# A change to a kernel

A Trainium2 kernel in raw Bass. Each change is traced through the code before it is run; then its result is given, and at the end why.

## The inputs

From the reference program:

~~~python
kernel_name = 'mk_seq_preln_d4_jaxref_r8_86aeb6'
~~~

The reference program's inputs, by name, type and shape:

~~~text
L0_attn_x: float32 [8, 256, 128]
L0_attn_Wq: float32 [128, 128]
L0_attn_bq: float32 [128]
L0_attn_Wk: float32 [128, 128]
L0_attn_bk: float32 [128]
L0_attn_Wv: float32 [128, 128]
L0_attn_bv: float32 [128]
L0_attn_Wo: float32 [128, 128]
L0_attn_bo: float32 [128]
L0_ffn_w1: float32 [2048, 128]
L0_ffn_v1: float32 [2048, 128]
L0_ffn_w2: float32 [2048, 128]
L0_ffn_router_w: float32 [8, 128]
L1_attn_Wqkv: float32 [384, 128]
L1_attn_Wproj: float32 [128, 128]
L1_attn_bproj: float32 [128]
L1_ffn_Wqkv: float32 [6, 128, 3072]
L1_ffn_q_scale: float32 [6, 64]
L1_ffn_k_scale: float32 [6, 64]
L1_ffn_Wo: float32 [6, 1024, 128]
L1_ffn_ln_g: float32 [6, 128]
L1_ffn_ln_b: float32 [6, 128]
L1_ffn_W1: float32 [6, 128, 682]
L1_ffn_b1: float32 [6, 682]
L1_ffn_W2: float32 [6, 341, 128]
L1_ffn_b2: float32 [6, 128]
L2_attn_wq: float32 [128, 128]
L2_attn_wk: float32 [128, 128]
L2_attn_wv: float32 [128, 128]
L2_ffn_Wqkv: float32 [6, 128, 3072]
L2_ffn_q_scale: float32 [6, 64]
L2_ffn_k_scale: float32 [6, 64]
L2_ffn_Wo: float32 [6, 1024, 128]
L2_ffn_ln_g: float32 [6, 128]
L2_ffn_ln_b: float32 [6, 128]
L2_ffn_W1: float32 [6, 128, 682]
L2_ffn_b1: float32 [6, 682]
L2_ffn_W2: float32 [6, 341, 128]
L2_ffn_b2: float32 [6, 128]
L3_attn_W_DQ: float32 [64, 8]
L3_attn_W_UQ: float32 [8, 64]
L3_attn_W_DKV: float32 [128, 8]
L3_attn_W_UKV: float32 [16, 128]
L3_attn_W_QR: float32 [64, 8]
L3_attn_W_KR: float32 [64, 8]
L3_attn_W_O: float32 [8, 8]
L3_attn_q_norm_w: float32 [8]
L3_attn_k_norm_w: float32 [8]
L3_ffn_ln1_g: float32 [128]
L3_ffn_ln1_b: float32 [128]
L3_ffn_ln2_g: float32 [128]
L3_ffn_ln2_b: float32 [128]
L3_ffn_wq: float32 [128, 128]
L3_ffn_bq: float32 [128]
L3_ffn_wk: float32 [128, 128]
L3_ffn_bk: float32 [128]
L3_ffn_wv: float32 [128, 128]
L3_ffn_bv: float32 [128]
L3_ffn_wo: float32 [128, 128]
L3_ffn_bo: float32 [128]
L3_ffn_gate_w: float32 [128, 8]
L3_ffn_gate_b: float32 [8]
L3_ffn_w1: float32 [8, 128, 512]
L3_ffn_b1: float32 [8, 512]
L3_ffn_w2: float32 [8, 512, 128]
L3_ffn_b2: float32 [8, 128]
~~~

## The kernel

This version passes the check below. Parts that the changes do not touch are left out, as marked.

~~~python
import concourse.bass as bass
from concourse import mybir
from contextlib import ExitStack
F32 = mybir.dt.float32
I32 = mybir.dt.int32
BF16 = mybir.dt.bfloat16
ALU = mybir.AluOpType
ACT = mybir.ActivationFunctionType
AX = mybir.AxisListType.X
P = 128
B, S, D = 8, 256, 128
HALVES = S // P
ROW = S * D // P
# ... lines 14 to 26 left out
def row(b, n=ROW, at=0):
    return bass.ds(b * n + at, n if at == 0 else n)
def half(b, t):
    return bass.ds(b * ROW + t * D, D)
class Steps:
    def __init__(self, eng, sem, turn, per_turn):
        self.eng, self.sem, self.turn, self.per_turn, self.n = eng, sem, turn, per_turn, 0
# ... lines 34 to 39 left out
class Shared:
    def __init__(self, sem):
        self.sem, self.kept, self.turns = sem, {}, {}
    def take(self, stage, names, turns):
        if stage not in self.kept:
            self.kept[stage], self.turns[stage] = [self.sem(stage + "_" + n) for n in names], 0
        before = self.turns[stage]
        self.turns[stage] += turns
        return self.kept[stage], before
class Chip:
    pass
def allocate(nc, ctx):
    c = Chip()
    def sb(name, shape, dt=F32):
        return ctx.enter_context(nc.sbuf_tensor(name, shape, dt))
    c.X = sb("X", [P, B * ROW])
    c.Y = sb("Y", [P, B * ROW])
    c.ident = sb("ident", [P, P])
    c.identb = sb("identb", [P, P], BF16)
    c.causal = sb("causal", [P, P], BF16)
    c.bands = sb("bands", [P, 2 * P + WINDOW], BF16)
    c.shift = sb("shift", [P, P])
    c.carry = sb("carry", [P, P])
    c.headmask = sb("headmask", [P, P])
    c.headcol = sb("headcol", [P, NH])
    c.iota8 = sb("iota8", [P, HALVES, EXPERTS])
    c.neg_half = sb("neg_half", [P, 64])
    c.stats = sb("stats", [P, HALVES, 6])
    c.mv = sb("mv", [P, HALVES, 2])
    c.vareps = sb("vareps", [P, 32])
    c.rstd = sb("rstd", [P, 32])
    c.xn = sb("xn", [P, HALVES, D])
    c.xT = sb("xT", [P, S])
    c.next_row = sb("next_row", [P, HALVES, D])
    c.next_rowT = sb("next_rowT", [P, S])
# ... lines 75 to 81 stand in the diff
    c.probsT = sb("probsT", [P, 2, 512])
    c.recip = sb("recip", [P, 2, 32])
    c.ctx = sb("ctx", [P, HALVES, INNER])
    c.ctx2 = sb("ctx2", [P, HALVES, INNER])
    c.raw = sb("raw", [P, 4, 512])
    c.ctxT = sb("ctxT", [P, 8, S])
    c.wA = sb("wA", [P, 3 * INNER])
    c.wB = sb("wB", [P, 8 * D])
    c.wC = sb("wC", [P, 2 * FF])
    c.wD = sb("wD", [P, 3 * D])
    c.rope = sb("rope", [P, 4, HALVES, 2 * DH])
    c.ropes = sb("ropes", [P, 4, HALVES, DH])
    c.scl = sb("scl", [P, 4, DH])
    c.cols = sb("cols", [P, 32])
    c.colsA = sb("colsA", [P, 8 * DEPTH])
    c.rows = sb("rows", [P, 4, D])
    c.big = sb("big", [P, 2 * EXPERTS * 512])
    c.sq = sb("sq", [P, 2, 512])
    c.turnA = sb("turnA", [P, 2, 512])
    c.turnB = sb("turnB", [P, 2, 512])
    c.qk = sb("qk", [P, HALVES, 2, INNER])
    c.ss = sb("ss", [P, HALVES, 32])
    c.rs = sb("rs", [P, 3, HALVES, 32])
    c.v1 = sb("v1", [P, HALVES, D + 4])
    c.kvblock = sb("kvblock", [P, D + NH])
    c.hT = sb("hT", [P, 3, S])
    c.onehotT = sb("onehotT", [EXPERTS, S])
    c.bottom = sb("bottom", [EXPERTS, D])
    c.ints = sb("ints", [P, 64], I32)
    c.newton = sb("newton", [P, 3, 64])
    c.small = sb("small", [P, 16, HALVES * EXPERTS])
    c.bank = [ctx.enter_context(nc.psum_tensor(f"bank{i}", [P, 512], F32)) for i in range(8)]
    return c
def setup(nc, sem, c, io):
    loaded, zeroed, built = sem("x_loaded"), sem("consts_zeroed"), sem("consts_built")
    with nc.Block() as block:
        @block.sync
        def _(sp):
            for b in range(B):
                sp.dma_start(c.X[:, b * ROW:(b + 1) * ROW].rearrange("p (t d) -> p t d", t=HALVES),
                             io["x"][b].rearrange("(t p) d -> p t d", p=P)).then_inc(loaded, 16)
            sp.dma_start(c.headmask[:, :], io["headmask"]).then_inc(loaded, 16)
            sp.dma_start(c.headcol[:, :], io["headcol"]).then_inc(loaded, 16)
            sp.wait_ge(loaded, 16 * (B + 2))
# ... lines 126 to 132 stand in the diff
            v.memset(c.v1[:, :, :], 1.0)
            v.memset(c.hT[:, :, :], 1.0)
            last = v.memset(c.probsT[:, :, :], 0.0)
            last.then_inc(zeroed, 1)
        @block.gpsimd
        def _(pool):
            pool.wait_ge(zeroed, 1)
            def where(tile, n, keep, base, mult, step, fill):
                return pool.affine_select(out=tile, in_=tile, pattern=[[step, n]], compare_op=keep, fill=fill,
                                          base=base, channel_multiplier=mult)
            where(c.ident[:, :], P, ALU.not_equal, 0, 1, -1, 1.0)
            where(c.identb[:, :], P, ALU.not_equal, 0, 1, -1, 1.0)
            where(c.shift[:, :], P, ALU.not_equal, 1, 1, -1, 1.0)
            where(c.carry[:, :], P, ALU.not_equal, 1 - P, 1, -P, 1.0)
            where(c.causal[:, :], P, ALU.is_ge, 0, 1, -1, MASKED)
            first_half, second_half = c.bands[:, 0:P], c.bands[:, P:2 * P + WINDOW]
            where(first_half, P, ALU.is_ge, 0, 1, -1, MASKED)
            other = where(second_half, P + WINDOW, ALU.is_ge, WINDOW, 1, -1, MASKED)
            other.then_inc(built, 1)
            pool.wait_ge(built, 1)
            where(first_half, P, ALU.is_ge, WINDOW, -1, 1, MASKED)
            where(second_half, P + WINDOW, ALU.is_ge, 0, -1, 1, MASKED)
            pool.iota(c.small[:, 0, :].bitcast(I32), pattern=[[0, HALVES], [1, EXPERTS]], base=0,
                      channel_multiplier=0).then_inc(built, 1)
            pool.wait_ge(built, 2)
            pool.tensor_copy(c.iota8[:, :, :], c.small[:, 0, :].bitcast(I32).rearrange("p (t e) -> p t e", t=HALVES))
LN_STEPS = 2
class Norm:
    def __init__(self, c, src, gain=None, stage="norm", turns=B, bank=6):
        self.c, self.src, self.gain, self.bank = c, src, gain, c.bank[bank]
        names = ("var_ready", "rstd_ready", "xn_ready", "xT_in_psum", "xT_ready")
        (self.var_ready, self.rstd_ready, self.xn_ready, self.xT_in_psum,
         self.xT_ready), self.before = c.shared.take(stage, names, turns)
    def source(self, b, t):
        if self.src is None:
            return self.c.xn[:, t, :]
        return self.src[:, half(b, t)]
    def vector(self, v, b, step, turn=None):
        c, turn = self.c, (b if turn is None else turn) + self.before
# ... lines 172 to 180 left out
        for t in range(HALVES):
            last = v.tensor_scalar(c.xn[:, t, :], self.source(b, t), c.mv[:, t, 0:1], c.rstd[:, t:t + 1],
                                   ALU.subtract, ALU.mult)
        last.then_inc(self.xn_ready, 1)
    def pool(self, g, turn):
        c, turn = self.c, turn + self.before
        g.wait_ge(self.var_ready, turn + 1)
        g.tensor_tensor(c.rstd[:, 0:HALVES], c.vareps[:, 0:HALVES], c.neg_half[:, 0:HALVES],
# ... lines 189 to 192 left out
    def transpose(self, pe, turn):
        c, turn = self.c, turn + self.before
        pe.wait_ge(self.xn_ready, turn + 1)
        for t in range(HALVES):
            last = pe.transpose(self.bank[:, t * P:(t + 1) * P], c.xn[:, t, :], c.ident[:, :])
# ... lines 198 to 201 left out
        c, turn = self.c, turn + self.before
# ... lines 203 to 208 left out
class Core:
# ... lines 210 to 218 left out
        self.at, n = [], 0
# ... lines 220 to 225 left out
    def scores(self, pe, turn, h):
        c = self.c
        out = c.bank[h % 2]
        at = 0
        for t in range(HALVES):
            q, k = self.operands(h)
            first = self.blocks[t][0]
            k0 = first[0] * P + first[1]
# ... lines 234 to 246 left out
        for i, (t, kt, k0, kn, at) in enumerate(self.at):
# ... lines 248 to 266 left out
        turn = turn + self.before
# ... lines 268 to 279 left out
        c, H, turn = self.c, self.heads, turn + self.before
# ... lines 281 to 304 left out
    def normalise(self, v, turn, group):
# ... lines 306 to 311 left out
        for t in range(HALVES):
            dst = c.ctx[:, t, group * n * (w - 1):(group + 1) * n * (w - 1)].rearrange("p (h w) -> p h w", h=n)
            last = v.tensor_tensor(dst, src[:, t, :, 0:w - 1],
                                   rec[:, t, :].unsqueeze(2).broadcast_to((P, n, w - 1)), ALU.mult)
        last.then_inc(self.ctx_ready, 1)
    def scalar(self, a, turn):
        c, H, turn = self.c, self.heads, turn + self.before
# ... lines 319 to 331 left out
class NarrowHeads:
# ... lines 333 to 340 left out
        self.at = (0, self.span[0])
# ... lines 342 to 378 left out
        c, turn = self.c, turn + self.before
# ... lines 380 to 394 left out
    def pick_q(self, v, turn, h):
        c = self.c
        v.tensor_scalar(c.qT[:, 1 + h % 4, :], c.qT[:, 0, :], c.headcol[:, h:h + 1], None,
                        ALU.mult).then_inc(self.q_alone, 1)
    def vector(self, v, turn):
        c, turn = self.c, turn + self.before
# ... lines 401 to 415 left out
        for t in range(HALVES):
            last = v.tensor_copy(c.ctx[:, t, 0:D].rearrange("p (h d) -> p h d", h=NH),
                                 rec[:, t, :].unsqueeze(2).broadcast_to((P, NH, HD)))
# ... lines 419 to 421 left out
        v.tensor_tensor(c.ctxT[:, 0, :], c.bank[4][:, 0:S], c.ctxT[:, 1, :], ALU.mult).then_inc(self.ctxT_ready, 1)
# ... lines 423 to 431 left out
        c, turn = self.c, turn + self.before
# ... lines 433 to 513 left out
def add_rows(v, step, x, b, more, bias=None):
    first = v.tensor_tensor(x[:, row(b)], x[:, row(b)], more, ALU.add)
    if bias is None:
        return first
    step.after(first)
    halves = x[:, row(b)].rearrange("p (t d) -> p t d", t=HALVES)
    return v.tensor_tensor(halves, halves, bias.unsqueeze(1).broadcast_to((P, HALVES, D)), ALU.add)
NEWTON_STEPS = 11
def rsqrt(v, step, c, x, y, part=None):
    n = x.shape[-1]
    ints, a, b, y2 = c.ints[:, 0:n], c.newton[:, 0, 0:n], c.newton[:, 1, 0:n], c.newton[:, 2, 0:n]
    if part != 1:
        step.after(v.tensor_scalar(ints, x.bitcast(I32), 1, None, ALU.logical_shift_right))
        step.after(v.tensor_scalar(a.bitcast(I32), ints, -1.0, MAGIC, ALU.mult, ALU.add))
    newton = ((a, b), (b, a), (a, y))
    for src, dst in newton if part is None else (newton[0:1], newton[1:])[part]:
        step.after(v.tensor_tensor(y2, src, src, ALU.mult))
        step.after(v.scalar_tensor_tensor(out=y2, in0=y2, scalar=-0.5, in1=x, op0=ALU.mult, op1=ALU.mult))
        step.after(v.scalar_tensor_tensor(out=dst, in0=y2, scalar=1.5, in1=src, op0=ALU.add, op1=ALU.mult))
def experts(nc, sem, c, name, io, x, gated):
# ... lines 534 to 551 left out
    def over(col):
        return col.unsqueeze(2).broadcast_to((P, HALVES, EXPERTS))
    with nc.Block() as block:
# ... lines 555 to 620 left out
        def _(a):
            a.wait_ge(loaded, all_loaded)
            a.activation(c.cols[:, 30:31], c.neg_half[:, 0:1], ACT.Silu if gated else ACT.Relu)
# ... lines 624 to 643 left out
        def _(v):
            v.wait_ge(loaded, all_loaded)
            def hottest(step, src, top_k, dst):
                step.after(v.tensor_reduce(top_k, src, AX, ALU.max))
                step.after(v.tensor_tensor(equal, src, over(top_k), ALU.is_equal))
                step.after(v.scalar_tensor_tensor(out=cand, in0=equal, scalar=-float(EXPERTS), in1=c.iota8[:, :, :],
                                                  op0=ALU.mult, op1=ALU.add))
                step.after(v.tensor_reduce(top[:, 5, :], cand, AX, ALU.min))
                step.after(v.tensor_tensor(dst, cand, over(top[:, 5, :]), ALU.is_equal))
            with v.Fori(0, B) as b:
# ... lines 654 to 657 left out
                if gated:
                    step.after(v.tensor_copy(logits, psum))
                    hottest(step, logits, top[:, 0, :], best1)
                    step.after(v.scalar_tensor_tensor(out=rest, in0=best1, scalar=MASKED, in1=logits, op0=ALU.mult,
# ... lines 662 to 665 left out
                    step.after(v.tensor_scalar(top[:, 4, :], top[:, 3, :], 0.5, 0.5, ALU.mult, ALU.add))
                    step.after(v.tensor_scalar(top[:, 5, :], top[:, 3, :], -0.5, 0.5, ALU.mult, ALU.add))
                    step.after(v.tensor_tensor(weight, best1, over(top[:, 4, :]), ALU.mult))
                    step.after(v.tensor_tensor(tmp, best2, over(top[:, 5, :]), ALU.mult))
                    step.after(v.tensor_tensor(weight, weight, tmp, ALU.add))
                    share = weight
                else:
                    step.after(v.tensor_tensor(logits, psum, c.rows[:, 0, 0:EXPERTS].unsqueeze(1)
                                               .broadcast_to((P, HALVES, EXPERTS)), ALU.add))
# ... lines 675 to 680 left out
                def gather(e):
                    v.wait_ge(down_in_psum, b * EXPERTS + e + 1)
                    src = c.bank[4 + e % 2]
                    for t in range(HALVES):
                        part, acc = src[:, t * D:(t + 1) * D], c.ctx[:, t, 0:D]
                        if e == 0:
                            last = v.tensor_scalar(acc, part, share[:, t, e:e + 1], None, ALU.mult)
                        else:
                            last = v.scalar_tensor_tensor(out=acc, in0=part, scalar=share[:, t, e:e + 1], in1=acc,
                                                          op0=ALU.mult, op1=ALU.add)
                    last.then_inc(acc_done, 1)
                    v.wait_ge(acc_done, b * EXPERTS + e + 1)
                for e in range(EXPERTS):
                    if gated:
# ... lines 695 to 697 left out
                        v.tensor_tensor(hidden[:, e % 2, :], c.sq[:, e % 2, :], c.bank[2 * (e % 2) + 1][:, :],
                                        ALU.mult).then_inc(hidden_ready, 1)
# ... lines 700 to 702 left out
                halves = x[:, row(b)].rearrange("p (t d) -> p t d", t=HALVES)
                step.after(v.tensor_tensor(halves, halves, c.ctx[:, :, 0:D], ALU.add))
                if not gated:
                    v.wait_ge(bias_in_psum, b + 1)
                    step.after(v.tensor_tensor(x[:, row(b)], x[:, row(b)], c.bank[7][:, S:2 * S], ALU.add))
# ... lines 708 to 710 left out
def linear_attention(nc, sem, c, name, io, x):
# ... lines 712 to 724 left out
    with nc.Block() as block:
# ... lines 726 to 764 left out
        def _(a):
            a.activation(c.cols[:, 30:31], c.neg_half[:, 0:1], ACT.Exp)
# ... lines 767 to 774 left out
        def _(v):
            v.wait_ge(loaded, 64)
            with v.Fori(0, B) as b:
# ... lines 778 to 793 left out
                v.tensor_tensor(c.kvblock[:, 0:D], c.bank[3][:, 0:D], c.headmask[:, :], ALU.mult)
                v.tensor_scalar(c.kvblock[:, D:D + NH], c.headcol[:, :], c.bank[3][:, D:D + 1], None,
                                ALU.mult).then_inc(kv_ready, 1)
# ... lines 797 to 801 left out
                for t in range(HALVES):
                    last = v.tensor_tensor(c.ctx[:, t, 0:D].rearrange("p (h d) -> p h d", h=NH),
                                           num[:, t, 0:D].rearrange("p (h d) -> p h d", h=NH),
                                           den[:, t, :].unsqueeze(2).broadcast_to((P, NH, HD)), ALU.mult)
# ... lines 806 to 809 left out
def rotary_attention(nc, sem, c, name, io, x):
# ... lines 811 to 818 left out
    with nc.Block() as block:
# ... lines 820 to 844 left out
        def _(a):
            a.activation(c.cols[:, 30:31], c.neg_half[:, 0:1], ACT.Exp)
# ... lines 847 to 857 left out
        def _(v):
            v.wait_ge(loaded, 32)
            with v.Fori(0, B) as b:
# ... lines 861 to 874 left out
                halves = x[:, row(b)].rearrange("p (t d) -> p t d", t=HALVES)
                v.tensor_tensor(halves, halves, c.ctx[:, :, 0:D], ALU.add)
                step.end()
def rotate(v, src, straight, crossed, n, width, cos, sin):
# ... lines 879 to 881 left out
    def each(t):
        return t.unsqueeze(1).broadcast_to((P, n, t.shape[-1]))
    v.tensor_tensor(straight, src, each(cos), ALU.mult)
    v.tensor_tensor(crossed[:, :, 0:h], src[:, :, h:width], each(sin[:, 0:h]), ALU.mult)
    return v.tensor_tensor(crossed[:, :, h:width], src[:, :, 0:h], each(sin[:, h:width]), ALU.mult)
def latent_attention(nc, sem, c, name, io, x):
# ... lines 888 to 898 left out
    with nc.Block() as block:
# ... lines 900 to 936 left out
        def _(a):
            a.activation(c.cols[:, 30:31], c.neg_half[:, 0:1], ACT.Exp)
# ... lines 939 to 949 left out
        def _(v):
# ... lines 951 to 953 left out
            v.tensor_tensor(tiles[:, 8, :], c.bank[0][:, 3 * D:4 * D], c.headmask[:, :],
                            ALU.mult).then_inc(value_ready, 1)
            v.tensor_tensor(blocks[:, 0:3 * D].rearrange("p (n d) -> p n d", n=3),
                            c.bank[0][:, 0:3 * D].rearrange("p (n d) -> p n d", n=3),
                            c.headmask[:, :].unsqueeze(1).broadcast_to((P, 3, D)), ALU.mult)
            v.wait_ge(value_in_psum, 1)
            v.tensor_tensor(blocks[:, 3 * D:4 * D], c.bank[1][:, 0:D], c.headmask[:, :],
                            ALU.mult).then_inc(blocks_ready, 1)
            with v.Fori(0, B) as b:
# ... lines 963 to 970 left out
                step.after(v.tensor_scalar(ss, ss, 1.0 / HD, RMS_EPS, ALU.mult, ALU.add))
                rsqrt(v, step, c, ss, c.rs[:, 0, :, :].rearrange("p t h -> p (t h)"))
                for t in range(HALVES):
                    last = v.tensor_tensor(c.turnA[:, t, 0:2 * D].rearrange("p (h d) -> p h d", d=HD),
                                           c.bank[t][:, 0:2 * D].rearrange("p (h d) -> p h d", d=HD),
                                           c.rs[:, 0, t, :].unsqueeze(2).broadcast_to((P, 2 * NH, HD)), ALU.mult)
                step.after(last)
                for t in range(HALVES):
                    for which in range(2):
                        src = c.turnA[:, t, which * D:(which + 1) * D].rearrange("p (h d) -> p h d", d=HD)
                        dst = qk[:, t, 0] if which == 0 else src
                        last = v.tensor_tensor(dst, src, c.rows[:, 0, which * HD:(which + 1) * HD].unsqueeze(1)
                                               .broadcast_to((P, NH, HD)), ALU.mult)
# ... lines 984 to 993 left out
                v.tensor_tensor(x[:, row(b)], x[:, row(b)], c.bank[7][:, 0:S], ALU.add)
                step.end()
def norm_rows(nc, c):
    (var_ready, rstd_ready, step_v), before = c.shared.take("rows", ("var_ready", "rstd_ready", "steps"), B)
    with nc.Block() as block:
        @block.gpsimd
        def _(g):
            with g.Fori(0, B) as b:
                g.wait_ge(var_ready, before + b + 1)
                g.tensor_tensor(c.rstd[:, 0:HALVES], c.vareps[:, 0:HALVES], c.neg_half[:, 0:HALVES],
                                ALU.pow).then_inc(rstd_ready, 1)
        @block.vector
        def _(v):
            with v.Fori(0, B) as b:
                step = Steps(v, step_v, before + b, LN_STEPS)
                for t in range(HALVES):
                    last = v.bn_stats(c.stats[:, t, :], c.X[:, half(b, t)])
                step.after(last)
                v.memset(c.vareps[:, 30:31], 0.0)
                for t in range(HALVES):
                    last = v.bn_aggr(c.mv[:, t, :], c.stats[:, t, :])
                step.after(last)
                v.tensor_scalar(c.vareps[:, 0:HALVES], c.mv[:, :, 1], LN_EPS, None, ALU.add).then_inc(var_ready, 1)
                v.wait_ge(rstd_ready, before + b + 1)
                for t in range(HALVES):
                    v.tensor_scalar(c.Y[:, half(b, t)], c.X[:, half(b, t)], c.mv[:, t, 0:1], c.rstd[:, t:t + 1],
                                    ALU.subtract, ALU.mult)
                step.end()
def add_back(nc, c):
    with nc.Block() as block:
        @block.vector
        def _(v):
            v.tensor_tensor(c.X[:, :], c.X[:, :], c.Y[:, :], ALU.add)
QK_CHUNKS = 4
CHUNKS = 3 * INNER // 512
ROTATED = HALVES * QK_CHUNKS
CHUNK_ORDER = [(0, 0), (0, 4), (0, 1), (0, 2), (0, 5), (0, 3), (1, 0), (1, 4), (1, 1), (1, 2), (1, 5), (1, 3)]
QK_ORDER = [x for x in CHUNK_ORDER if x[1] < QK_CHUNKS]
PE_XT_SLOT, PE_CHUNK_SLOT = 0, 1
PE_CHUNK_SLOTS = {1 + j // 2: [j - j % 2, j - j % 2 + 1] for j in range(HALVES * CHUNKS)}
ACT_CHUNK_SLOTS = {1 + k: v for k, v in PE_CHUNK_SLOTS.items()}
DVE_ROTATE_SLOTS = {3: (0,), 4: (1, 2), 5: (3,), 6: (4,), 7: (5, 6), 8: (7,)}
DVE_RSQRT_SLOT = 9
PE_CTXT_SLOTS = {8: (0, 1), 9: (2, 3)}
COPY_CTXT_SLOTS = {9: (0, 1), 10: (2, 3)}
COPY_LAST_SLOT = 10
# ... lines 1040 to 1047 stand in the diff
AT = (0, P)
FIRST_KEY = (0, P - WINDOW)
GROUPS_OF_2 = NH // 2
def windowed_transformers(nc, sem, c, name, io):
    w = io[name]
    names = ("attn_weights", "ff_weights", "tables_loaded", "tables_ready", "attn_added", "ff_added", "steps",
             "row_copied", "rowT_in_psum", "xT_ready", "chunk_in_psum", "chunk_copied", "chunk_squared",
             "straight_ready", "chunk_rotated", "sum_ready", "rs_ready", "first_half_scaled", "second_half_scaled", "qkT_in_psum",
             "qT_copied", "kT_copied", "scores_ready", "negmax_ready", "probs_ready", "probsT_in_psum",
             "probsT_ready", "ctx_in_psum", "recip_ready", "ctx_ready", "ctxT_in_psum", "ctxT_by_scalar",
             "ctxT_by_vector", "out_in_psum", "shifted_in_psum", "shifted_ready", "kept_ready", "ff_in_psum",
             "gelu_ready", "hidden_ready", "ff_out_in_psum", "ff_steps")
    s = Chip()
    (s.attn_weights, s.ff_weights, tables_loaded, s.tables_ready, s.attn_added, s.ff_added, s.steps,
     s.row_copied, s.rowT_in_psum, s.xT_ready, s.chunk_in_psum, s.chunk_copied, s.chunk_squared,
     s.straight_ready, s.chunk_rotated, s.sum_ready, s.rs_ready, s.first_half_scaled, s.second_half_scaled, s.qkT_in_psum,
     s.qT_copied, s.kT_copied, s.scores_ready, s.negmax_ready, s.probs_ready, s.probsT_in_psum,
     s.probsT_ready, s.ctx_in_psum, s.recip_ready, s.ctx_ready, s.ctxT_in_psum, s.ctxT_by_scalar,
     s.ctxT_by_vector, s.out_in_psum, s.shifted_in_psum, s.shifted_ready, s.kept_ready, s.ff_in_psum,
     s.gelu_ready, s.hidden_ready, s.ff_out_in_psum, ff_steps) = [sem(name + "_" + n) for n in names]
    ff_norm = Norm(c, None, (c.cols[:, 0:1], c.cols[:, 1:2]), "window_norm", 0, 4)
    wqkv, wo = c.wA[:, :], c.wB[:, :]
    w1, w2 = c.wC[:, :], c.wD[:, :]
    n_attn, n_ff = 16 * 3, 16 * 3
    vn, tn = HALVES * NH * (DH + 1), 8 * S
    V = (c.V, c.big[:, 0:vn].rearrange("p (t h e) -> p t h e", t=HALVES, h=NH))
    qT = (c.qT, c.big[:, vn:vn + tn].rearrange("p (k s) -> p k s", k=8))
    kT = (c.kT, c.big[:, vn + tn:vn + 2 * tn].rearrange("p (k s) -> p k s", k=8))
    ctx = (c.ctx, c.ctx2)
    at = vn + 2 * tn
    hT = (c.hT, c.big[:, at:at + 3 * S].rearrange("p (k s) -> p k s", k=3))
# ... lines 1079 to 1081 left out
    def scale(eng, t, w0, w1):
        n = (w1 - w0) * NH
        both = c.qk[:, t, w0:w1, :].rearrange("p w (h d) -> p (w h) d", d=DH)
        return eng.tensor_tensor(both, both, c.rs[:, 0, t, w0 * NH:w1 * NH].unsqueeze(2).broadcast_to((P, n, DH)),
                                 ALU.mult)
# ... lines 1087 to 1103 left out
        for (tq, tk, k0, kn, at, to) in blocks:
            last = pe.transpose(c.bank[2 + h % 2][0:kn, to:to + P], c.probs[:, h % 2, at:at + kn], c.ident[:, :])
        last.then_inc(s.probsT_in_psum, 1)
    def pe_weigh(pe, turn, j, h, first):
        group, w = h // 2, DH + 1
        pe.wait_ge(s.probsT_ready, turn * NH + h + 1)
        if h % 2 == 0 and not (first and group < 2):
            pe.wait_ge(s.ctx_ready, turn * GROUPS_OF_2 + group - 1)
        if h == 2 and first:
# ... lines 1113 to 1122 left out
    def pe_prepare(pe, q, slot, alone=False, start=False):
        if slot == PE_XT_SLOT:
            pe.wait_ge(s.row_copied, q + 1)
# ... lines 1126 to 1130 left out
            for t in range(HALVES):
                last = pe.transpose(c.bank[6][:, t * P:(t + 1) * P], c.next_row[:, t, :], c.ident[:, :])
            last.then_inc(s.rowT_in_psum, 1)
        for i in PE_CHUNK_SLOTS.get(slot, ()):
# ... lines 1135 to 1141 left out
        for i in PE_QKT_SLOTS.get(slot, ()):
# ... lines 1143 to 1157 left out
    def pe_finish(pe, turn, j, slot, alone=False):
        for i in PE_CTXT_SLOTS.get(slot, ()):
# ... lines 1160 to 1169 left out
                                        ctx[j][:, t, at:at + P], c.ident[:, :])
            last.then_inc(s.ctxT_in_psum, 1)
        if slot == PE_OUT_SLOT:
            pe.wait_ge(s.ctxT_by_scalar, (turn + 1) * 2)
            pe.wait_ge(s.ctxT_by_vector, (turn + 1) * 2)
            for t in range(HALVES):
                for k in range(8):
                    last = pe.matmul(c.bank[7][:, t * D:(t + 1) * D], c.ctxT[:, k, t * P:(t + 1) * P],
                                     wo[:, k * D:(k + 1) * D], start=(k == 0), stop=(k == 7))
            last.then_inc(s.out_in_psum, 1)
    def pe_window(pe, turn, j, first=False, last=False):
        for h in range(NH):
            pe_turn_probs(pe, turn, h)
            if h + 2 < NH:
                pe_scores(pe, turn, j, h + 2)
            elif not last:
                pe_scores(pe, turn + 1, 1 - j, h + 2 - NH)
            if h >= 1:
                pe_weigh(pe, turn, j, h - 1, first)
            elif not first:
                pe_weigh(pe, turn - 1, 1 - j, NH - 1, False)
            if not first:
                pe_finish(pe, turn - 1, 1 - j, h, last)
            if not last:
                pe_prepare(pe, turn + 1, h, False, first)
        if last:
            pe_weigh(pe, turn, j, NH - 1, False)
            pe_shift(pe, turn - (B - 1), 0)
            for slot in range(NH):
                pe_finish(pe, turn, j, slot, True)
            ff_norm.transpose(pe, turn - (B - 1))
# ... lines 1201 to 1208 stand in the diff
                g.wait_ge(s.chunk_copied, q * len(CHUNK_ORDER) + CHUNK_ORDER.index((t, k)) + 1)
                if m >= 2:
                    g.wait_ge(s.sum_ready, q * ROTATED + m - 1)
                cos = c.ropes[:, 2 * (k // 2), t, :].unsqueeze(1).broadcast_to((P, 8, DH))
                g.tensor_tensor(c.turnA[:, m % 2, :].rearrange("p (h d) -> p h d", h=8),
                                c.raw[:, m % 4, :].rearrange("p (h d) -> p h d", h=8), cos,
                                ALU.mult).then_inc(s.straight_ready, 1)
            if m >= 1:
                t, k = QK_ORDER[m - 1]
                g.wait_ge(s.straight_ready, q * ROTATED + m)
                g.wait_ge(s.chunk_rotated, q * ROTATED + m)
                g.tensor_tensor(c.qk[:, t, k // 2, (k % 2) * 512:(k % 2) * 512 + 512], c.turnA[:, (m - 1) % 2, :],
                                c.turnB[:, (m - 1) % 2, :], ALU.add).then_inc(s.sum_ready, 1)
        if slot == POOL_SCALE_SLOT:
            g.wait_ge(s.rs_ready, q + 1)
            g.wait_ge(s.sum_ready, (q + 1) * ROTATED)
            scale(g, 0, 0, 2).then_inc(s.first_half_scaled, 1)
    def act_probs(a, turn, h):
        a.wait_ge(s.negmax_ready, turn * NH + h + 1)
        for t in range(HALVES):
            last = a.activation(c.probs[:, h % 2, AT[t]:AT[t] + SPAN[t]], c.bank[h % 2][:, AT[t]:AT[t] + SPAN[t]],
                                ACT.Exp, bias=c.negmax[:, h, t:t + 1])
        last.then_inc(s.probs_ready, 1)
    def act_copy_probs(a, turn, h):
        a.wait_ge(s.probsT_in_psum, turn * NH + h + 1)
        k0, kn, to = blocks[2][2:4] + blocks[2][5:6]
        a.activation(c.probsT[:, h % 2, 0:2 * P], c.bank[2 + h % 2][:, 0:2 * P], ACT.Identity)
        a.activation(c.probsT[k0:k0 + kn, h % 2, to:to + P], c.bank[2 + h % 2][0:kn, to:to + P],
                     ACT.Identity).then_inc(s.probsT_ready, 1)
    def act_copy_chunks(a, q, j, slot):
        for i in ACT_CHUNK_SLOTS.get(slot, ()):
# ... lines 1240 to 1252 left out
    def act_prepare(a, q, j, slot):
        hi = D // 2
        if slot == PE_XT_SLOT:
            a.wait_ge(s.rowT_in_psum, q + 1)
            a.activation(c.next_rowT[0:hi, :], c.bank[6][0:hi, 0:S], ACT.Identity)
            a.activation(c.next_rowT[hi:D, 0:1], c.bank[6][hi:D, 0:1], ACT.Copy, scale=0.0)
            a.activation(c.next_rowT[hi:D, 1:S], c.bank[6][hi:D, 0:S - 1], ACT.Identity).then_inc(s.xT_ready, 1)
        for i in COPY_QKT_SLOTS.get(slot, ()):
# ... lines 1261 to 1263 left out
    def act_finish(a, turn, slot):
        for i in COPY_CTXT_SLOTS.get(slot, ()):
# ... lines 1266 to 1268 left out
    def act_window(a, turn, j, first=False, last=False):
        for h in range(NH):
# ... lines 1271 to 1277 left out
            if not first:
# ... lines 1279 to 1292 left out
    def dve_normalise(v, turn, j, group):
# ... lines 1294 to 1300 left out
        v.tensor_tensor(dst, src[:, :, 0:DH].rearrange("p (t h) d -> p t h d", t=HALVES),
                        rec.rearrange("p (t h) -> p t h", t=HALVES).unsqueeze(3).broadcast_to((P, HALVES, 2, DH)),
                        ALU.mult).then_inc(s.ctx_ready, 1)
    def dve_prepare(v, step, q, j, slot):
        ss, rs = c.ss[:, :, :].rearrange("p t h -> p (t h)"), c.rs[:, 0, :, :].rearrange("p t h -> p (t h)")
        for m in DVE_ROTATE_SLOTS.get(slot, ()):
# ... lines 1307 to 1315 left out
            for to, frm in ((0, h2), (h2, 0)):
                last = v.tensor_tensor(out[:, :, to:to + h2], src[:, :, frm:frm + h2],
                                       sin[:, to:to + h2].unsqueeze(1).broadcast_to((P, 8, h2)), ALU.mult)
# ... lines 1319 to 1330 left out
        for i in COPY_QKT_SLOTS.get(slot, ()):
            if i % 2 == 1:
                v.wait_ge(s.qkT_in_psum, q * 8 + i + 1)
                v.tensor_copy(part_of(kT[j], i // 2), c.bank[7][:, :]).then_inc(s.kT_copied, 1)
    def dve_finish(v, turn, b, slot):
        for i in COPY_CTXT_SLOTS.get(slot, ()):
            if i % 2 == 1:
                v.wait_ge(s.ctxT_in_psum, turn * 4 + i + 1)
                v.tensor_copy(part_of(c.ctxT, i), c.bank[6][:, :]).then_inc(s.ctxT_by_vector, 1)
        if slot == DVE_OUT_SLOT:
            v.wait_ge(s.out_in_psum, turn + 1)
            v.tensor_tensor(c.Y[:, row(b)], c.Y[:, row(b)], c.bank[7][:, 0:S], ALU.add).then_inc(s.attn_added, 1)
    def dve_steps(v, q):
        return Steps(v, s.steps, q, 1 + NEWTON_STEPS)
    def dve_window(v, turn, b, j, first=False, last=False):
        step = None if last else dve_steps(v, turn + 1)
        for h in range(NH):
            if h + 1 < NH:
                dve_negmax(v, turn, h + 1)
            elif not last:
                dve_negmax(v, turn + 1, 0)
            if h % 2 == 1 and h >= 3:
                dve_normalise(v, turn, j, (h - 3) // 2)
            elif h == 1 and not first:
                dve_normalise(v, turn - 1, 1 - j, GROUPS_OF_2 - 1)
            if not first:
                dve_finish(v, turn - 1, b - 1, h)
            if not last:
                dve_prepare(v, step, turn + 1, 1 - j, h)
        if last:
            dve_normalise(v, turn, j, GROUPS_OF_2 - 1)
            for slot in range(NH):
                dve_finish(v, turn, b, slot)
                if slot == COPY_LAST_SLOT:
# ... lines 1365 to 1370 stand in the diff
        for t in range(HALVES):
            last = pe.matmul(c.bank[3][:, t * hi:(t + 1) * hi], c.shift[:, :],
                             c.Y[:, bass.ds(b * ROW + t * D + hi, hi)], start=True, stop=(t == 0))
            if t == 1:
                last = pe.matmul(c.bank[3][:, t * hi:(t + 1) * hi], c.carry[:, :],
                                 c.Y[:, bass.ds(b * ROW + hi, hi)], start=False, stop=True)
        last.then_inc(s.shifted_in_psum, 1)
    def pe_ff_out(pe, turn, j):
        pe.wait_ge(s.hidden_ready, (turn + 1) * 3)
        pe.wait_ge(s.ff_added, FF_FROM + turn)
        for t in range(HALVES):
            for k, (at, n) in enumerate(FF_CHUNKS):
                m = n + (k == 2)
# ... lines 1384 to 1390 stand in the diff
        for k, (at, n) in enumerate(FF_CHUNKS):
            if not first:
                pe.wait_ge(s.hidden_ready, turn * 3 + k - 2)
            for side in range(2):
# ... lines 1395 to 1417 stand in the diff
            a.wait_ge(s.ff_in_psum, turn * 3 + k + 1)
# ... lines 1419 to 1426 stand in the diff
        v.wait_ge(s.kept_ready, turn + 1)
        ff_norm.vector(v, b, step, turn)
        step.end()
# ... lines 1430 to 1436 stand in the diff
            v.wait_ge(s.gelu_ready, turn * 3 + k + 1)
            v.scalar_tensor_tensor(out=hT[j][0:n, k, :], in0=c.bank[k][0:n, 0:S],
# ... lines 1439 to 1446 stand in the diff
            @block.sync
            def _(sp):
                sp.dma_start(c.rope[:, :, :, 0:DH], w["rope"]).then_inc(tables_loaded, 16)
                with sp.Fori(layer0, layer1) as d:
                    sp.wait_ge(s.attn_added, ATTN_FROM + d * B - 1)
                    sp.dma_start(wqkv, w["wqkv"][bass.ds(d, 1)].rearrange("a p n -> (a p) n")).then_inc(s.attn_weights, 16)
                    sp.dma_start(c.scl[:, :, :].rearrange("p a b -> p (a b)"),
                                 w["scales"][bass.ds(d, 1)].rearrange("a n -> (a n)").partition_broadcast(P)).then_inc(s.attn_weights, 16)
                    sp.wait_ge(s.attn_added, ATTN_FROM + d * B)
                    sp.dma_start(wo, w["wo"][bass.ds(d, 1)].rearrange("a p n -> (a p) n")).then_inc(s.attn_weights, 16)
                    sp.wait_ge(s.ff_added, FF_FROM + d * B)
                    sp.dma_start(w1, w["w1"][bass.ds(d, 1)].rearrange("a p n -> (a p) n")).then_inc(s.ff_weights, 16)
                    sp.dma_start(w2, w["w2"][bass.ds(d, 1)].rearrange("a p n -> (a p) n")).then_inc(s.ff_weights, 16)
                    sp.dma_start(c.cols[:, 0:8], w["cols"][bass.ds(d, 1)].rearrange("a p n -> (a p) n")).then_inc(s.ff_weights, 16)
                sp.wait_ge(s.attn_weights, n_attn * layer1)
                sp.wait_ge(s.ff_weights, n_ff * layer1)
            @block.tensor
            def _(pe):
                def layer(d, last):
                    turn = d * B
                    pe_scores(pe, turn, 0, 0)
                    pe_scores(pe, turn, 0, 1)
                    pe_window(pe, turn, 0, first=True)
                    with pe.Fori(0, B // 2 - 1) as pair:
                        pe_window(pe, turn + pair * 2 + 1, 1)
                        pe_window(pe, turn + pair * 2 + 2, 0)
# ... lines 1473 to 1481 stand in the diff
                        if slot == PE_CHUNK_SLOT:
                            pe.wait_ge(s.attn_weights, weights)
                        pe_prepare(pe, turn, slot, True, True)
                prepare(layer0 * B, range(NH), (layer0 + 1) * n_attn)
                with pe.Fori(layer0, layer1 - 1) as d:
                    layer(d, False)
                layer(layer1 - 1, True)
            @block.gpsimd
            def _(g):
                def prepare(d, slots):
                    for slot in slots:
                        if slot == PE_XT_SLOT:
                            g.wait_ge(s.tables_ready, d + 1)
                        pool_prepare(g, d * B, 0, slot)
                def layer(d, last):
                    with g.Fori(1, B) as b:
                        for slot in range(NH):
                            pool_prepare(g, d * B + b, b, slot)
                    pool_ff(g, d * B, 0)
# ... lines 1501 to 1508 stand in the diff
                layer(layer1 - 1, True)
            @block.scalar
            def _(a):
                def prepare(turn, slots):
                    for slot in slots:
                        act_copy_chunks(a, turn, 0, slot)
                        act_prepare(a, turn, 0, slot)
                def layer(d, last):
                    turn = d * B
                    a.activation(c.cols[:, 30:31], c.neg_half[:, 0:1], ACT.Exp)
                    act_probs(a, turn, 0)
                    act_window(a, turn, 0, first=True)
                    with a.Fori(0, B // 2 - 1) as pair:
                        act_window(a, turn + pair * 2 + 1, 1)
                        act_window(a, turn + pair * 2 + 2, 0)
                    a.wait_ge(s.ff_weights, d * n_ff + n_ff)
# ... lines 1525 to 1533 stand in the diff
                layer(layer1 - 1, True)
            @block.vector
            def _(v):
                if number == 0:
                    v.sem_inc(s.attn_added, ATTN_FROM)
                    v.sem_inc(s.ff_added, FF_FROM)
                v.wait_ge(tables_loaded, 16 * (number + 1))
                v.memset(c.recip[:, 0, 31:32], 0.0)
                v.memset(V[1][:, :, :, :], 1.0)
                v.memset(hT[1][:, :, :], 1.0)
                def tables(d):
                    v.wait_ge(s.attn_weights, (d + 1) * n_attn)
                    v.tensor_tensor(c.ropes[:, :, :, :], c.rope[:, :, :, 0:DH],
                                    c.scl[:, :, :].unsqueeze(2).broadcast_to((P, 4, HALVES, DH)),
                                    ALU.mult).then_inc(s.tables_ready, 1)
                    v.wait_ge(s.tables_ready, d + 1)
                def prepare(d, step, slots):
                    for slot in slots:
                        if slot == PE_XT_SLOT:
                            tables(d)
                        dve_prepare(v, step, d * B, 0, slot)
                def layer(d, last):
                    turn = d * B
                    dve_negmax(v, turn, 0)
                    dve_window(v, turn, 0, 0, first=True)
                    with v.Fori(0, B // 2 - 1) as pair:
                        dve_window(v, turn + pair * 2 + 1, pair * 2 + 1, 1)
                        dve_window(v, turn + pair * 2 + 2, pair * 2 + 2, 0)
                    dve_window(v, turn + B - 1, B - 1, 1, last=True)
# ... lines 1563 to 1571 stand in the diff
                step = dve_steps(v, layer0 * B)
                prepare(layer0, step, range(NH))
                step.end()
                with v.Fori(layer0, layer1 - 1) as d:
                    layer(d, False)
                layer(layer1 - 1, True)
    return run
def store(nc, sem, c, io):
    stored = sem("stored")
    with nc.Block() as block:
        @block.sync
        def _(sp):
            for b in range(B):
                sp.dma_start(io["out"][b].rearrange("(t p) d -> p t d", p=P),
                             c.X[:, b * ROW:(b + 1) * ROW].rearrange("p (t d) -> p t d", t=HALVES)).then_inc(stored, 16)
            sp.wait_ge(stored, 16 * B)
STOP = 99
def program(nc, io):
    with ExitStack() as ctx:
        c = allocate(nc, ctx)
        def sem(name):
            return ctx.enter_context(nc.semaphore(name))
        c.shared = Shared(sem)
        setup(nc, sem, c, io)
        transformer = windowed_transformers(nc, sem, c, "wt", io)
        def layer_on_Y(body):
            norm_rows(nc, c)
            body()
            add_back(nc, c)
        def last_block():
            plain_attention(nc, sem, c, "a3", io, c.Y, False, True)
            experts(nc, sem, c, "e3", io, c.Y, False)
# ... lines 1604 to 1613 left out
        for part in parts[:STOP]:
            part()
# ... lines 1616 to 1667 left out
        for k, (at, n) in enumerate(FF_CHUNKS):
# ... lines 1669 to 1714 left out
~~~

## The check

Each version is built for the chip and then run in the instruction-level simulator with its race detector on. The run must end, and the outputs must be finite and agree with the reference within bounds. A version can fail by a data race, a semaphore race, a deadlock, NaN or inf, wrong values, a read of memory that it has not written, or a refusal by the build. The simulator fills memory that was never written with NaN and refuses most reads of bytes that still belong to an earlier tile. The race detector takes semaphore waits and drains, with what follows from them, as order. Queue order serves between TensorE's matmuls and transposes, except in the row-tile case below; on another engine it does not order a compute instruction's write after an earlier compute instruction's read, whatever the distance. It also counts as data races, when nothing orders them, two engines on one PSUM bank and 32-partition quadrant, reads included; two matmuls from different row tiles of one tiling mode into one bank and quadrant; and two Pool instructions in which different Q7 cores both read or both write the same 16 partitions, the cores being counted from each operand's start partition. A wait on an engine's compute instruction covers its earlier compute instructions. Most reads of SBUF or PSUM bytes last written under another tensor's name are refused, padding included.

## Change 1, to the kernel above

~~~diff
--- before.py
+++ after.py
@@ -75,7 +75,7 @@
     c.qT = sb("qT", [P, 8, S])
     c.kT = sb("kT", [P, 8, S])
     c.V = sb("V", [P, HALVES, NH, DH + 1])
-    c.spare = sb("spare", [P, 1])
+    c.one = sb("one", [P, 1])
     c.sums = sb("sums", [P, HALVES, NH])
     c.negmax = sb("negmax", [P, NH, HALVES])
     c.probs = sb("probs", [P, 2, 512])
@@ -126,7 +126,7 @@
         @block.vector
         def _(v):
             for tile, value in ((c.ident, 0.0), (c.identb, 0.0), (c.causal, 0.0), (c.bands, 0.0),
-                                (c.shift, 0.0), (c.carry, 0.0), (c.neg_half, -0.5)):
+                                (c.shift, 0.0), (c.carry, 0.0), (c.one, 1.0), (c.neg_half, -0.5)):
                 last = v.memset(tile[:, :], value)
             v.memset(c.V[:, :, :, :], 1.0)
             v.memset(c.xT[:, :], 0.0)
@@ -1040,8 +1040,8 @@
 PE_OUT_SLOT, DVE_OUT_SLOT = 11, 12
 PE_QKT_SLOTS = {12: (0, 1), 13: (2, 3), 14: (4, 5), 15: (6, 7)}
 COPY_QKT_SLOTS = {12: (0,), 13: (1, 2), 14: (3, 4), 15: (5, 6, 7)}
-PREPARE_IN_FF = {2: (0, 1, 2), 3: (3, 4, 5), 4: (6, 7, 8), 5: (9, 10, 11), 6: (12, 13), 7: (14, 15)}
-POOL_ROTATE_SLOTS = {2: (0,), 3: (1, 2), 4: (3,), 5: (4,), 6: (5, 6), 7: (7,), 8: (8,)}
+PREPARE_IN_FF = {2: ((0,), (1,)), 3: ((2,), (3,)), 4: ((4,), (5,)), 5: ((6,), (7, 8)), 6: ((9, 10), (11,)), 7: ((12, 13), (14, 15))}
+POOL_ROTATE_SLOTS = {2: (0,), 3: (1,), 4: (2, 3), 5: (4,), 6: (5,), 7: (6, 7), 8: (8,)}
 POOL_SCALE_SLOT = 10
 ATTN_FROM, FF_FROM = 2, B
 SPAN = (P, P + WINDOW)
@@ -1201,8 +1201,8 @@
     def pool_prepare(g, q, b, slot):
         if slot == PE_XT_SLOT:
             g.wait_ge(s.ff_added, FF_FROM + q - B + 1)
-            g.memset(c.spare[:, 0:1], 0.0)
-            g.tensor_copy(c.next_row[:, :, :].rearrange("p t d -> p (t d)"), c.Y[:, row(b)]).then_inc(s.row_copied, 1)
+            g.tensor_tensor(c.next_row[:, :, :].rearrange("p t d -> p (t d)"), c.Y[:, row(b)],
+                            c.one[:, 0:1].broadcast_to((P, ROW)), ALU.mult).then_inc(s.row_copied, 1)
         for m in POOL_ROTATE_SLOTS.get(slot, ()):
             if m < ROTATED:
                 t, k = QK_ORDER[m]
@@ -1365,6 +1365,8 @@
                     dve_ff_norm(v, turn - (B - 1), 0)
         else:
             step.end()
+    def beside_ff(step, part):
+        return PREPARE_IN_FF[step][part] if step in PREPARE_IN_FF else ()
     def pe_shift(pe, turn, b):
         pe.wait_ge(s.attn_added, ATTN_FROM + turn + 1)
         hi = D // 2
@@ -1384,7 +1386,7 @@
                 last = pe.matmul(c.bank[5][:, t * D:(t + 1) * D], hT[j][0:m, k, t * P:(t + 1) * P],
                                  w2[0:m, k * D:(k + 1) * D], start=(k == 0), stop=(k == 2))
         last.then_inc(s.ff_out_in_psum, 1)
-    def pe_ff_step(pe, turn, b, j, first=False, last=False):
+    def pe_ff_step(pe, turn, b, j, first, last, beside):
         if not last:
             pe_shift(pe, turn + 1, b + 1)
         ff_norm.wait_transposed(pe, turn)
@@ -1395,23 +1397,25 @@
                 done = pe.matmul(c.bank[k][0:n, side * S:(side + 1) * S],
                                  w1[:, side * FF + at:side * FF + at + n], c.xT[:, :], start=True, stop=True)
             done.then_inc(s.ff_in_psum, 1)
+        beside(b, 0)
         if not first:
             pe_ff_out(pe, turn - 1, 1 - j)
         if not last:
             ff_norm.transpose(pe, turn + 1)
+        beside(b, 1)
     def pool_ff(g, turn, b):
         g.wait_ge(s.shifted_in_psum, turn + 1)
-        g.memset(c.spare[:, 0:1], 0.0)
         hi = D // 2
-        g.tensor_copy(c.xn[:, :, 0:hi],
-                      c.Y[:, row(b)].rearrange("p (t d) -> p t d", t=HALVES)[:, :, 0:hi]).then_inc(s.kept_ready, 1)
+        kept = c.Y[:, row(b)].rearrange("p (t d) -> p t d", t=HALVES)[:, :, 0:hi]
+        one = c.one[:, 0:1].unsqueeze(1).broadcast_to((P, HALVES, hi))
+        g.tensor_tensor(c.xn[:, :, 0:hi], kept, one, ALU.mult).then_inc(s.kept_ready, 1)
         ff_norm.pool(g, turn)
     def act_shifted(a, turn):
         hi = D // 2
         a.wait_ge(s.shifted_in_psum, turn + 1)
         a.activation(c.xn[:, :, hi:D], c.bank[3][:, 0:D].rearrange("p (t d) -> p t d", t=HALVES),
                      ACT.Identity).then_inc(s.shifted_ready, 1)
-    def act_ff_step(a, turn, last=False):
+    def act_ff_step(a, turn, b, last, beside):
         if not last:
             act_shifted(a, turn + 1)
         for k, (at, n) in enumerate(FF_CHUNKS):
@@ -1419,8 +1423,10 @@
             a.activation(c.probs[0:n, :, :].rearrange("p a b -> p (a b)")[:, k * S:(k + 1) * S],
                          c.bank[k][0:n, S:2 * S], ACT.Gelu,
                          bias=c.cols[0:n, 5 + k:6 + k]).then_inc(s.gelu_ready, 1)
+        beside(b, 0)
         if not last:
             ff_norm.scalar(a, turn + 1)
+        beside(b, 1)
     def dve_ff_norm(v, turn, b):
         step = Steps(v, ff_steps, turn, LN_STEPS)
         v.wait_ge(s.shifted_ready, turn + 1)
@@ -1430,7 +1436,7 @@
     def dve_ff_add(v, turn, b):
         v.wait_ge(s.ff_out_in_psum, turn + 1)
         v.tensor_tensor(c.Y[:, row(b)], c.Y[:, row(b)], c.bank[5][:, 0:S], ALU.add).then_inc(s.ff_added, 1)
-    def dve_ff_step(v, turn, b, j, first=False, last=False):
+    def dve_ff_step(v, turn, b, j, first, last, beside):
         if not last:
             dve_ff_norm(v, turn + 1, b + 1)
         for k, (at, n) in enumerate(FF_CHUNKS):
@@ -1439,8 +1445,10 @@
                                    scalar=c.cols[0:n, 2 + k:3 + k],
                                    in1=c.probs[0:n, :, :].rearrange("p a b -> p (a b)")[:, k * S:(k + 1) * S],
                                    op0=ALU.add, op1=ALU.mult).then_inc(s.hidden_ready, 1)
+        beside(b, 0)
         if not first:
             dve_ff_add(v, turn - 1, b - 1)
+        beside(b, 1)
     def run(number):
         layer0, layer1 = number * DEPTH, (number + 1) * DEPTH
         with nc.Block() as block:
@@ -1473,9 +1481,8 @@
                     pe_window(pe, turn + B - 1, 1, last=True)
                     pe.wait_ge(s.ff_weights, d * n_ff + n_ff)
                     for b in range(B):
-                        pe_ff_step(pe, turn + b, b, b % 2, first=(b == 0), last=(b == B - 1))
-                        if not last:
-                            prepare(turn + B, PREPARE_IN_FF.get(b, ()), (d + 2) * n_attn)
+                        pe_ff_step(pe, turn + b, b, b % 2, b == 0, b == B - 1, lambda step, part: last or prepare(
+                            turn + B, beside_ff(step, part), (d + 2) * n_attn))
                     pe_ff_out(pe, turn + B - 1, 1)
                 def prepare(turn, slots, weights):
                     for slot in slots:
@@ -1501,8 +1508,8 @@
                     for b in range(B):
                         if b + 1 < B:
                             pool_ff(g, d * B + b + 1, b + 1)
-                        if not last:
-                            prepare(d + 1, PREPARE_IN_FF.get(b, ()))
+                        for part in range(0 if last else 2):
+                            prepare(d + 1, beside_ff(b, part))
                 prepare(layer0, range(NH))
                 with g.Fori(layer0, layer1 - 1) as d:
                     layer(d, False)
@@ -1525,9 +1532,8 @@
                     act_window(a, turn + B - 1, 1, last=True)
                     a.activation(c.cols[:, 30:31], c.neg_half[:, 0:1], ACT.Gelu)
                     for b in range(B):
-                        act_ff_step(a, turn + b, last=(b == B - 1))
-                        if not last:
-                            prepare(turn + B, PREPARE_IN_FF.get(b, ()))
+                        act_ff_step(a, turn + b, b, b == B - 1, lambda step, part: last or prepare(
+                            turn + B, beside_ff(step, part)))
                 prepare(layer0 * B, range(NH))
                 with a.Fori(layer0, layer1 - 1) as d:
                     layer(d, False)
@@ -1563,9 +1569,8 @@
                     v.wait_ge(s.ff_weights, d * n_ff + n_ff)
                     step = None if last else dve_steps(v, turn + B)
                     for b in range(B):
-                        dve_ff_step(v, turn + b, b, b % 2, first=(b == 0), last=(b == B - 1))
-                        if not last:
-                            prepare(d + 1, step, PREPARE_IN_FF.get(b, ()))
+                        dve_ff_step(v, turn + b, b, b % 2, b == 0, b == B - 1, lambda at, part: last or prepare(
+                            d + 1, step, beside_ff(at, part)))
                     dve_ff_add(v, turn + B - 1, B - 1)
                     if not last:
                         step.end()
~~~

### Trace

1. Hunks in order.
 - `allocate`: `c.spare` [P,1] becomes `c.one` [P,1], the same size.
 - `setup`: Vector also memsets `c.one` to 1.0.
 - Constants: `PREPARE_IN_FF` now holds two slot tuples per step; `POOL_ROTATE_SLOTS` moves m=2 from slot 3 to 4 and m=6 from slot 6 to 7.
 - `pool_prepare`: the memset of `c.spare` goes; the copy into `c.next_row` becomes a multiply by `c.one`.
 - New `beside_ff`.
 - `pe_ff_step`: `beside(b, 0)` before `pe_ff_out`, `beside(b, 1)` after the norm transpose.
 - `pool_ff`: memset removed; the copy into `c.xn` becomes a multiply.
 - `act_ff_step` and `dve_ff_step`: the same two calls, around `ff_norm.scalar` and `dve_ff_add`.
 - Four call sites in the PE, Pool, ACT and DVE layers.

2. `c.one`: who writes it before Pool reads it? The memset loop in `setup` writes it on Vector. The later `v.memset(c.probsT...)` carries `then_inc(zeroed, 1)`, and Pool does `pool.wait_ge(zeroed, 1)`. A wait on an engine's compute instruction covers its earlier compute instructions, so every later Pool read is ordered. Nothing printed writes `c.one` again.

3. Are the new Pool operands legal? `c.next_row` flattened is [128,256], `c.Y[:, row(b)]` is [128,256], and `c.one[:, 0:1].broadcast_to((P, ROW))` is [128,256] with step 0. In `pool_ff`, out and `kept` are [128,2,64], and `one` goes [128,1] to [128,1,1] to [128,2,64]. All are fp32 SBUF starting at partition 0, so core k keeps its own 16 partitions, and no PSUM is touched. Pool already runs an `ALU.mult` with a broadcast operand (`cos`). Multiplying by 1.0 preserves finite values.

4. Did the removed memsets order anything? Each wrote only `c.spare` and carried no increment. The waits `ff_added` and `shifted_in_psum` still stand ahead of the real instruction, and the increments `row_copied` and `kept_ready` stay on it. Whether a left-out line still names `c.spare` cannot be seen; no printed one does.

5. `next_row` reuse: the Pool write for q must follow PE's transposes for q-1. Pool at q-1 waited on `chunk_copied`. That copy needs the PE chunk, issued after the slot-0 transposes in TensorE order. This chain is unaffected by the new opcode. The `xn` write waits on `shifted_in_psum` for b+1; PE issues that shift after `ff_norm.transpose` of b, which read `xn`. Closed.

6. `POOL_ROTATE_SLOTS`: inside the window loop Pool runs only `pool_prepare` for slots 0..15. The order of m is 0..8 before and after, and scale stays at slot 10, so that stream is identical. Only the feed-forward cuts can feel the change.

7. Cuts: step 2 gives 0 | 1; step 3 gives 2 | 3; step 4 gives 4 | 5; step 5 gives 6 | 7,8; step 6 gives 9,10 | 11; step 7 gives 12,13 | 14,15. All sixteen slots appear once and ascending, so semaphore counts over a layer are unchanged. Pool runs both parts back to back, after `pool_ff` of b+1.

8. Does Pool wait forward across a cut? Pool at m emits sum m-1 after `chunk_rotated >= q*8 + m`, thus DVE rotation m-1. DVE rotations 0..7 sit in slots 3,4,4,5,6,7,7,8. Pool m=1..8 now sit in 3,4,4,5,6,7,7,8. Each needs a rotation of the same slot. With the old table m=2 in slot 3 needed rotation 1 of slot 4, which the new cuts would have separated; the edit aligns them. `chunk_copied` for m=0..7 comes from ACT slots 2,3,3,4,5,6,6,7, never later than Pool's.

9. Does anything wait on Pool's moved work? The DVE waits for reuse of `turnB` are left out. The two-deep buffer needs sum m-2: rotation 3 (slot 5) needs sum 1 (Pool slot 4), rotation 7 (slot 8) needs sum 5 (Pool slot 7). The four-deep `raw` needs the m-4 products: ACT m=6 (slot 6) needs Pool's m=2 (slot 4) and rotation 2 (slot 4); ACT m=7 (slot 7) needs Pool's m=3 (slot 4) and rotation 3 (slot 5). These buffer dependencies do not point forward.

10. Step 2, first trip with slots. Pool slot 0 waits `ff_added >= FF_FROM + d*8 + 1`, that is the add of b=0, which DVE makes in step 1 after PE's `pe_ff_out` of b=0. DVE's `tables` waits for `(d+2)*n_attn`. The sync engine loads the last of those after `attn_added` reaches `ATTN_FROM + (d+1)*8`, complete before this layer's FF loop, and its earlier FF waits are met. PE in `beside(2, 0)` waits on `row_copied`. Pool needs `tables_ready`, DVE gets there after hidden(2), and hidden(2) needs ACT's gelu(2) and PE's FF matmuls of b=2, issued before `beside(2, 0)`. No cycle.

11. A middle step, b=4, part 0 being slot 4.
 - Before it: PE has issued shift(5) and FF matmuls(4); ACT needs only those and earlier work; DVE norm(5) needs ACT's shifted copy and Pool's `pool_ff(5)`.
 - Pool reaches `pool_ff(5)` after slots 2,3, served by the other engines in step 3.
 - After it: `pe_ff_out(3)` needs hidden(3) and the add of b=2, both from DVE step 3. Transpose(5) needs `xn_ready`, made at the start of DVE step 4. ACT's scalar(5) and DVE's add(3) wait on those PE instructions.
 - None waits on part 1.

12. Could PE wait on a later part of ACT or DVE? Chunks 2,3 in PE slot 2 need their PSUM destinations free; ACT copies 0,1 in slot 2. For `PE_QKT_SLOTS`, transpose 3 in slot 13 needs the `kT` copy 1, done by DVE in slot 13. Transpose 5 in slot 14 needs copy 3 in slot 14. The step-7 cut between 13 and 14 holds. For step 6, Pool's scale waits on `rs_ready`. Its increment is left out, but even if it fell in slot 11, DVE needs nothing more from Pool before that, so no cycle forms.

13. Do parts moved earlier collide with FF buffers? FF uses banks 0-2, 3, 4, 5, and `xn`, `xT`, `probs`, `hT`, `Y`. Visible preparation uses banks 6 and 7, `next_row`, `next_rowT`, `raw`, `turnA`, `turnB`, `qk`, `qT`, `kT`, and reads row 0 of `Y` behind Pool's `ff_added` wait. Chunk bank selection is left out, so only the visible sets listed here, `Y` apart, can be called disjoint. Bank 7's last attention read is DVE's add with `attn_added`; the sync engine waits for the last row's before it loads `wo`, and PE waits for `attn_weights` ahead of its first chunk.

14. Python scoping: the lambdas run immediately, `last or prepare(...)` skips the last layer, and the DVE lambda names its argument `at`, leaving the `Steps` object `step` intact. Signatures match calls with five, six and seven arguments. `s.steps` increments keep their order, while the norm uses `ff_steps`.

15. Every traced count and operand closes. The riskiest new access is Pool's two-input read of `c.one` while writing `next_row`, closed by `pool.wait_ge(zeroed, 1)` and the retained `ff_added` wait. The riskiest order is the finer interleave, closed by the shifted `POOL_ROTATE_SLOTS`. A residual risk sits in left-out waits and chunk banks. The forecast is a pass.

Verdict before the run: it passes the check (chance of passing: 88 in 100).

### Result

The version passed the check.

## Why change 1 passed

A near version deadlocked:

~~~text
DeadlockException: Deadlock detected!
simulate(): machine quiescent with 13 timeline(s) still parked — deadlock:
  Core 0: DVE waits for PL, PL waits for DVE.
  The program has branches, so an instruction said to be still to come may never run.
  Core 0: DVE is stuck at I-8620 (BNStats, kernel.py:173): wt_kept_ready (Sem139) is 5 and must be >= 6. PL I-5069 (TensorTensor, kernel.py:1411) adds 1 on each pass of its loop, and PL is stuck in that loop at I-5133; 31 more instructions would add to it.
[cut]
~~~

From that version to this one:

~~~diff
--- before.py
+++ after.py
@@ -1042,5 +1042,5 @@
 COPY_QKT_SLOTS = {12: (0,), 13: (1, 2), 14: (3, 4), 15: (5, 6, 7)}
 PREPARE_IN_FF = {2: ((0,), (1,)), 3: ((2,), (3,)), 4: ((4,), (5,)), 5: ((6,), (7, 8)), 6: ((9, 10), (11,)), 7: ((12, 13), (14, 15))}
-POOL_ROTATE_SLOTS = {2: (0,), 3: (1, 2), 4: (3,), 5: (4,), 6: (5, 6), 7: (7,), 8: (8,)}
+POOL_ROTATE_SLOTS = {2: (0,), 3: (1,), 4: (2, 3), 5: (4,), 6: (5,), 7: (6, 7), 8: (8,)}
 POOL_SCALE_SLOT = 10
 ATTN_FROM, FF_FROM = 2, B
~~~

The place most easily broken is Pool's preparation beside the feed-forward steps. At index m Pool waits `g.wait_ge(s.chunk_rotated, q * ROTATED + m)`, which needs DVE rotation m-1. `DVE_ROTATE_SLOTS` puts rotation 1 in slot 4, and `PREPARE_IN_FF` ends step 3 after slot 3. The line `POOL_ROTATE_SLOTS = {2: (0,), 3: (1,), 4: (2, 3), ...}` keeps m=2 in slot 4, so Pool leaves step 3 without needing step 4.

The near version had `3: (1, 2)`. Pool in step 3 then needs rotation 1. DVE reaches it only in step 4, after `dve_ff_norm(v, turn + 1, b + 1)`, which waits for `kept_ready` from `pool_ff` of row 5, and Pool issues that only after step 3. Rows 0 to 4 give `kept_ready` 5, and row 5 needs 6: the message's "is 5 and must be >= 6". Pool's own wait at I-5133 is not named; `chunk_rotated` is likely.

Before change 1 the same early m=2 was protected by `3: (3, 4, 5)`, which put slots 3 and 4 in one step. The deciding rule comes from the code: each engine meets its waits in program order, so a wait must not need work that sits behind its own later increment.

On a chip. No chip run of this version is shown, and a pass in the simulator leaves that open.

The trace in hindsight. The forecast was right, and step 8 decided it: it named the old table's m=2, rotation 1 in slot 4, and the cut that would separate them. Step 11 supplied the other half, that DVE's norm of row 5 needs `pool_ff(5)`, which follows Pool's slots 2 and 3.

Step 14 is false in "calls with five, six and seven arguments": `act_ff_step` takes five, while `pe_ff_step` and `dve_ff_step` take seven each; none takes six.

Steps 9, 12 and 13 rested partly on left-out waits and chunk banks, step 4 on unseen uses of `c.spare`. The pass settles these for the simulator only, the build having accepted the broadcast operands of step 3.

To carry over. When preparation slots are divided among the steps of another loop, check for every cross-engine wait that its producer's slot falls in no later step than the waiter's, and that the producer does not first wait for something the waiter issues in its next step.
